# A change to a kernel

A Trainium2 kernel in raw Bass. Each change is traced through the code before it is run; then its result is given, and at the end why.

## The inputs

From the reference program:

~~~python
kernel_name = 'mk_dlrm_tower_d1_rec_r8_135d03'
~~~

The reference program's inputs, by name, type and shape:

~~~text
dense_ctx: float32 [1024, 16]
ids: int32 [1024, 50]
tbl_0: float32 [1000, 300]
tbl_1: float32 [12500, 300]
tbl_2: float32 [1000, 300]
tbl_3: float32 [1000, 300]
tbl_4: float32 [1250, 300]
tbl_5: float32 [12500, 300]
tbl_6: float32 [1250, 300]
tbl_7: float32 [1000, 300]
tbl_8: float32 [1250, 300]
tbl_9: float32 [12500, 300]
tbl_10: float32 [1000, 300]
tbl_11: float32 [12500, 300]
tbl_12: float32 [1250, 300]
tbl_13: float32 [1250, 300]
tbl_14: float32 [1250, 300]
tbl_15: float32 [1250, 300]
tbl_16: float32 [1000, 300]
tbl_17: float32 [1000, 300]
tbl_18: float32 [12500, 300]
tbl_19: float32 [1000, 300]
tbl_20: float32 [1000, 300]
tbl_21: float32 [1000, 300]
tbl_22: float32 [1250, 300]
tbl_23: float32 [1000, 300]
tbl_24: float32 [1000, 300]
tbl_25: float32 [1000, 300]
tbl_26: float32 [1250, 300]
tbl_27: float32 [1000, 300]
tbl_28: float32 [12500, 300]
tbl_29: float32 [1000, 300]
tbl_30: float32 [1000, 300]
tbl_31: float32 [1250, 300]
tbl_32: float32 [1000, 300]
tbl_33: float32 [1000, 300]
tbl_34: float32 [1000, 300]
tbl_35: float32 [1250, 300]
tbl_36: float32 [1250, 300]
tbl_37: float32 [1250, 300]
tbl_38: float32 [1000, 300]
tbl_39: float32 [1250, 300]
tbl_40: float32 [1000, 300]
tbl_41: float32 [1250, 300]
tbl_42: float32 [1250, 300]
tbl_43: float32 [1250, 300]
tbl_44: float32 [1000, 300]
tbl_45: float32 [1000, 300]
tbl_46: float32 [1250, 300]
tbl_47: float32 [1250, 300]
tbl_48: float32 [1250, 300]
tbl_49: float32 [1250, 300]
r_label_embedding: float32 [1024, 200, 300]
W_top1: float32 [216, 512]
b_top1: float32 [512]
W_top2: float32 [512, 256]
b_top2: float32 [256]
W_top3: float32 [256, 1]
L0_rec_w1: float32 [300, 8]
L0_rec_b1: float32 [8]
L0_rec_w2: float32 [8, 1]
L0_rec_w3: float32 [300, 8]
L0_rec_b3: float32 [8]
L0_rec_w4: float32 [8, 1]
L0_rec_w5: float32 [600, 300]
L0_rec_b5: float32 [300]
L0_rec_w6: float32 [300, 300]
L0_rec_b6: float32 [300]
L0_rec_w7: float32 [44850, 300]
L0_rec_b7: float32 [300]
L0_rec_w8: float32 [600, 300]
L0_rec_b8: float32 [300]
L0_rec_v: float32 [300, 4]
~~~

## The kernel

This version passes the check below. Parts that the changes do not touch are left out, as marked.

~~~python
from contextlib import ExitStack
import numpy as np
import concourse.bass as bass
from concourse import mybir
F32 = mybir.dt.float32
I32 = mybir.dt.int32
ALU = mybir.AluOpType
ACT = mybir.ActivationFunctionType
AX_X = mybir.AxisListType.X
P = 128
BATCH, FIELDS, EMB, LABELS, RANK, HIDDEN = 1024, 50, 300, 200, 4, 8
CTX, TOP1, TOP2 = 16, 512, 256
TILES = BATCH // P
PAD = float(-2 ** 32 + 1)
DISTANCES = EMB // 2
FINE = 5
COARSE = DISTANCES // FINE
THIRD = P // 3
LEFT = EMB - 2 * P - THIRD
PARTS = [(0, COARSE), (2, 1), (3, COARSE // 3), (1, COARSE)]
PART_AT = [0, 30, 31, 41]
FOLDED = (FINE + 1) // 2
ODD = COARSE * LEFT
PHASE_ROWS = [P, P, 2 * ODD, 3 * THIRD]
UNITS = sum(n for _, n in PARTS)
CHUNKS = UNITS * FINE
STAGGER = PART_AT[3]
STARTS = [UNITS * (t // 2) + STAGGER * (t % 2) for t in range(TILES)]
ENDS = [at + UNITS for at in STARTS]
TOTAL = ENDS[-1]
RING = 3
W7_RING = 4
PLACES = 3
HH = 448
FG = 5
NFG = FIELDS // FG
HALF = 2 * FG
HALVES = NFG
SLAB = 8
SLABS = LABELS // SLAB
SLOTS = 4
X_SLOTS = FIELDS // SLAB
END_SLOTS = X_SLOTS + SLOTS
OUT8 = 2
Z_RING = 3
DIAGS = 10
JUNK = 3
LAB_FIELDS = SLOTS * SLAB
QC, QCN = 120, 2 * EMB // 120
EC, ECN = 100, EMB // 100
ZW = LABELS + CTX
ZC, ZCN = ZW // 2, 2
M1, M2 = TOP1 // P, TOP2 // P
CONSTS, FOLD_CONSTS = 8, 6
CHAIN = 8
HEAD_ABS = 2 * FG
NA = 30
GROUPS = [range(NA), range(NA, FIELDS)]
BY_DVE = [range(22, NA), range(40, FIELDS)]
BY_PE = [range(22), range(NA, 40)]
# ... lines 61 to 63 left out
def active(u):
    return sorted((t for t in range(TILES) if STARTS[t] <= u < ENDS[t]), key=lambda t: t % 2)
def part_of(u):
    return sum(u % UNITS >= at for at in PART_AT) - 1
def part_count(u):
    return u // UNITS * len(PARTS) + part_of(u)
def phase_of(u):
    return PARTS[part_of(u)][0], u % UNITS - PART_AT[part_of(u)]
def rows_of(u):
    return PHASE_ROWS[phase_of(u)[0]]
def chunks_of(u):
    return FOLDED if phase_of(u)[0] == 2 else FINE
CHUNKS_IN_ROUND = sum(chunks_of(u) for u in range(UNITS))
def chunks_before(u):
    return u // UNITS * CHUNKS_IN_ROUND + sum(chunks_of(v) for v in range(u % UNITS))
def shifts_of(u):
    return FOLDED if phase_of(u)[0] == 2 else FINE
def fills_of(u):
    return (shifts_of(u) + 1) // 2
def begins_part(u):
    return u % UNITS in PART_AT
def fills_up_to(u):
    return sum(fills_of(v) for v in range(u + 1) if begins_part(v))
def slots_of(u):
    slots = [t % 2 for t in active(u)]
    return slots[0], len(slots)
def hh_at(t):
    return t % 2 * 2 + t // 2 % 2
def gathers(t, j=0):
    alone = t % 2 == 0 and j == NFG - 1
    return 16 * FG * (t // 2 + 1 - alone)
def wsums_before(t):
    return sum(DVE0) + (t - 1) * 2 * FIELDS if t else 0
COST = {"dots": 40, "wsums": 45, "slab": 32, "mask": 15, "normalise": 8, "pooled": 9}
CROSS, UNIT, GATHER, LOAD_W7, LOAD_SLAB = (0, 8, 14), (0, 29, 57), 70, 20, 33
FIRST_SLABS = 58
FIRST_CROSS, GATHERED, FIRST_GATHER, PACE = 45, -230, 63, 75
def plan():
    before, items, tail = [], [[] for _ in range(TOTAL)], []
# ... lines 103 to 115 left out
    def slot_free(n):
        if switch is not None and n >= switch:
            if n < switch + X_SLOTS:
                return weighed[TILES - 1, HALVES - 1]
            return slab_end[n - END_SLOTS]
        return slab_end[n - SLOTS] if n >= SLOTS else weighed.get((1, HALVES - 1), 1e9)
    while c < TOTAL or len(slab_end) < len(slabs):
# ... lines 123 to 159 left out
        if item:
            left = sum(COST[kind] for kind, t, _ in dots + rest if t == rest[0][1])
            urgent = held or left > (STARTS[rest[0][1]] - 9 - u) * (UNIT[2] - CROSS[2]) * 0.8
        if item and at <= now and (urgent or nslab >= wanted or slab_at > now):
            pass
        elif slab and slab_at <= now and (nslab < wanted + 4 or c == TOTAL):
            item = slab
        elif not (item and at <= now):
            now = min(when for when in (1e9 if held else due, at, slab_at) if when > now)
            continue
        here.append(item)
# ... lines 171 to 190 left out
        if kind == "wsums":
            weighed[t, h] = now
            if t + 1 < TILES and (t + 1, h) not in landed:
                gather_end = max(gather_end, now) + GATHER
                landed[t + 1, h] = gather_end + 25
        if kind == "pooled" and t == TILES - 1:
            switch = (nslab + 2 * SLOTS - 1) // SLOTS * SLOTS
    loads = [load[1:] for load in sorted(loads, key=lambda load: load[0])]
# ... lines 199 to 208 left out
BEFORE, ITEMS, TAIL, POOL_TICKS, LOADS, SWITCH = plan()
LABELLED = {item[1]: u for u in range(TOTAL) for item in ITEMS[u] if item[::2] == ("slab", SLABS - 1)}
BY_POOL = [(TILES - 1) * SLABS + s for s in range(1, SLABS, 3)]
TAIL = [(kind, t, s) for kind, t, s in TAIL if t * SLABS + s not in BY_POOL]
assert all((kind, t * SLABS + s) != ("slab", n) for n in BY_POOL for u in ITEMS for kind, t, s in u)
FIRST_SLABS_OF_Z = -(-ZC // SLAB)
FIRST_SUMS = sum(n % SLABS < FIRST_SLABS_OF_Z for n in BY_POOL)
FIRST_Z_SUMS = SLAB * FIRST_SUMS
WARM_ROWS, WARM_COLS = 24, 200
ROWS_OF = {"dots": HALF, "slab": SLAB}
ROWS_BEFORE, _rows = {}, JUNK
for _item in [("dots", 0, h) for h in range(HALVES)] + BEFORE + [i for u in ITEMS for i in u] + TAIL:
    ROWS_BEFORE[_item] = _rows
    _rows += ROWS_OF.get(_item[0], 0)
QUEUED_ROWS = _rows
FIRST_Z_ROWS = max(ROWS_BEFORE[item] for item in TAIL
                   if item[1] == TILES - 1 and item[2] < FIRST_SLABS_OF_Z) + SLAB
def slab_slot(n):
    if n < SWITCH:
        return n % SLOTS, n // SLOTS + 1
    turn, slot = divmod(n - SWITCH + SLOTS, END_SLOTS)
    return slot, turn + (SWITCH // SLOTS if slot < SLOTS else 1)
def schedule():
    at = {}
    for u in range(1, TOTAL):
        if begins_part(u):
            first = u - (9 if phase_of(u)[0] == 2 else 5)
            for n in range(fills_of(u)):
                at[(first + n) * FINE + 2] = ("fill", u, n)
    for t in range(TILES):
        if t:
            at[(STARTS[t] - 7) * FINE + 2] = ("qt", t, 0)
            at[(STARTS[t] - 6) * FINE + 2] = ("h", t, 0)
        if ENDS[t] < TOTAL:
# ... lines 243 to 247 left out
    for t in range(TILES):
        tick = (LABELLED.get(t, TOTAL) + 1) * FINE + 2
        taken = sorted(at)
        while any(tick - 4 < k < tick + 19 for k in taken):
# ... lines 252 to 255 left out
        for n, name in enumerate(tops):
            at[tick + 4 * n] = (name, t, 0)
    end = [("f7t", TILES - 1, 0), ("out8", TILES - 1, 0)] + [(name, t, 0) for t in late for name in (last_tops if t == TILES - 1 else tops)]
    copies = {}
    for tick, (name, of, n) in sorted(at.items()):
        if name == "f7t":
            copies.setdefault(tick - 2, []).append(("f7s", of, 0))
        if name == "fill" and phase_of(of)[0] >= 2:
            copies.setdefault(tick - 2, []).append(("dup", of, n))
        copies.setdefault(tick + (2 if name == "fill" else 3), []).append((name, of, n))
    return at, end, copies
BURSTS, END_BURSTS, COPIES = schedule()
def dlrm_tower(nc, ids, tables, labels, ctx_in, w_score, b_rep, w5, w6, b7_in, w7, w8a_in, w8b,
               v_i, v_j, top1, bias1, top2, bias2, top3, ident_in, y_out):
    with ExitStack() as ctx:
        def sb(name, shape, dt=F32):
            return ctx.enter_context(nc.sbuf_tensor(name, shape, dt))
        def ps(name, shape):
            return ctx.enter_context(nc.psum_tensor(name, shape, F32))
        def sem(name):
            return ctx.enter_context(nc.semaphore(name))
        ident = sb("ident", [P, P])
        w5_sb = sb("w5_sb", [QC + 1, QCN, EMB])
        w68 = sb("w68", [EC + 1, ECN, EMB])
        w8_sb = sb("w8_sb", [EC + 1, ECN, EMB])
        top1_sb = sb("top1_sb", [ZC, ZCN, TOP1])
        bias1_sb = sb("bias1_sb", [P, M1])
# ... lines 283 to 306 left out
        small = sb("small", [P, EMB])
        qt = big[:, 0:QCN * P]
        f7t, ht = (big[:, n * ECN * P:(n + 1) * ECN * P] for n in range(2))
        ones = big[96:P, (QCN - 1) * P:2 * ECN * P]
# ... lines 311 to 319 left out
        def early(rows, *dims):
            n = int(np.prod(dims))
            at[0] += n
            view = lab_flat[0:rows, LAB_FIELDS * EMB - at[0]:LAB_FIELDS * EMB - at[0] + n]
            return view.rearrange("p (a b) -> p a b", a=dims[0]) if len(dims) == 2 else view
        score_w = early(HIDDEN, 2, EMB + 1)
        score_v = early(HIDDEN, 2, P)
        w6t = early(EC, ECN, EMB + 1)
        w8a = early(EC, ECN, EMB)
        b7 = early(EC + 1, ECN, EC + 1)
        junk = sb("junk", [P, JUNK, EMB], mybir.dt.bfloat16)
        waste = sb("waste", [P, 2, EMB], mybir.dt.bfloat16)
        z = sb("z", [P, Z_RING, ZW])
        context = sb("context", [P, TILES, CTX])
        acc = ps("acc", [P, 3, 512])
        coarse = ps("coarse", [P, 2, 512])
        misc = ps("misc", [P, 512])
        heads = ps("heads", [P, 2, 512])
        h1_banks = [acc[:, 0, 0:P], acc[:, 1, 0:P], acc[:, 2, 0:P], coarse[:, 0, 0:P]]
        h2_banks = [misc[:, 0:P], coarse[:, 1, 0:P]]
        score_consts = sem("score_consts")
        fold_consts = sem("fold_consts")
# ... lines 342 to 362 left out
        cross_ready = sem("cross_ready")
# ... lines 364 to 366 left out
        coarse_ready = sem("coarse_ready")
        fine_ready = sem("fine_ready")
        chunk_ready = sem("chunk_ready")
        unit_used = sem("unit_used")
        pe_step = sem("pe_step")
        copied = sem("copied")
        out8_ready = sem("out8_ready")
        slab_loaded = [sem(f"slab_loaded{i}") for i in range(END_SLOTS)]
        y_stored = sem("y_stored")
        multiplied = sem("multiplied")
        sums_done = sem("sums_done")
        copy_ready = sem("copy_ready")
        context_ready = sem("context_ready")
        v_rows = prod[:].rearrange("p r m b -> p (r m b)")[:, 0:2 * CHUNKS * RANK].rearrange(
            "p (two n) -> p two n", two=2)
        label_rows = labels.rearrange("(t p) k e -> t p (k e)", p=P)
        def row_of(t, n):
            return lab[:, n, :] if t == 1 and n < LAB_FIELDS else x[:, n, :]
        def slab_place(slot):
            if slot < SLOTS:
                return lab[:, slot * SLAB:(slot + 1) * SLAB, :]
            return x[:, (slot - SLOTS) * SLAB:(slot - SLOTS + 1) * SLAB, :]
        row8 = heads[:, :, EMB + 1:EMB + 1 + EMB // 2]
        def hh_cols(u, start, *tail):
            tiles = active(u)
            cols = hh[:, bass.ds(hh_at(tiles[0]), 1), bass.ds(start, 1)]
            step = hh_at(tiles[-1]) - hh_at(tiles[0])
            return bass.AP(tensor=cols.tensor, offset=cols.offset,
                           ap=[list(cols.ap[0]), [max(step, 1) * HH, len(tiles)]]
                           + [list(dim) for dim in tail])
        HEAD_BURSTS = [("qt", 0, 0), ("h", 0, 0)] + [("fill", 0, n) for n in range(fills_of(0))]
        steps_in_order = HEAD_BURSTS + [BURSTS[tick] for tick in sorted(BURSTS)] + END_BURSTS
        Z_TURNED = {t: 3 + steps_in_order.index(("zt", t, 0)) for t in range(TILES - 1)}
        Q_TURNED = {t: 3 + steps_in_order.index(("qt", t, 0)) for t in range(TILES)}
        class Steps:
            def __init__(self):
                self.pe = self.copied = self.fine = self.out8 = 0
            def copy(self, name, u, n):
                if name == "fill":
                    self.fine += 1
                elif name == "out8":
                    self.out8 += 1
                elif name == "dup":
                    self.copied += (1 + (phase_of(u)[0] == 2)) * len(range(2 * n, min(2 * n + 2, shifts_of(u))))
                else:
                    self.copied += {"f7s": 1, "qt": 2, "h": 2, "f7t": 2, "zt": 1, "h1": M1, "h2": M2,
                                    "y": 1, "z_first": 1, "h1_first": 0, "z_rest": 1, "h1_rest": M1,
                                    "h2_rest": M2}[name]
        block = ctx.enter_context(nc.Block())
        @block.sync
        def _(sp):
            sp.dma_start(ids_sb[:, 0, :], ids[0:P, :]).then_inc(first_ids, 16)
            sp.dma_start(score_w, w_score).then_inc(score_consts, 16)
            sp.dma_start(score_v, b_rep).then_inc(score_consts, 16)
            sp.dma_start(v_rows[:, 0, :], v_i).then_inc(g_consts, 16)
            sp.dma_start(v_rows[:, 1, :], v_j).then_inc(g_consts, 16)
            sp.dma_start(ident[:], ident_in).then_inc(ident_loaded, 16)
            last = ECN - 1
            for dst, src in ((w6t, w6), (w8a, w8a_in), (w8_sb[0:EC], w8b[0:EC]), (b7[0:EC], b7_in[0:EC]),
                             (w8_sb[EC:EC + 1, last, :], w8b[EC:EC + 1, last, :]),
                             (b7[EC:EC + 1, last, :], b7_in[EC:EC + 1, last, :])):
                sp.dma_start(dst, src).then_inc(fold_consts, 16)
            last = QCN - 1
            for dst, src in ((w5_sb[0:QC], w5[0:QC]), (w5_sb[QC:QC + 1, last, :], w5[QC:QC + 1, last, :]),
                             (top1_sb[:], top1), (top2_sb[:], top2), (bias1_sb[:], bias1),
                             (bias2_sb[:], bias2), (top3_sb[:], top3), (context[:], ctx_in)):
                sp.dma_start(dst, src).then_inc(consts, 16)
            for kind, n in LOADS:
                if kind == "w7":
# ... lines 436 to 445 left out
                elif SWITCH <= n < SWITCH + X_SLOTS:
                    sp.wait_ge(wsum_done, wsums_before(TILES))
                else:
                    held = n - SLOTS if n < SWITCH else n - END_SLOTS
                    if held in BY_POOL:
                        sp.wait_ge(sums_done, SLAB * (BY_POOL.index(held) + 1))
                    else:
                        sp.wait_ge(rows_done, ROWS_BEFORE["slab", held // SLABS, held % SLABS] + SLAB)
                sp.dma_start(slab_place(slot).rearrange("p k e -> p (k e)"),
# ... lines 455 to 457 left out
        def _(pool):
# ... lines 459 to 461 left out
            def gather(t, n):
                pool.indirect_dma_start(
                    out=row_of(t, n), out_offset=None, in_=tables[n],
                    in_offset=bass.IndirectOffsetOnAxis(ap=ids_sb[:, t, n:n + 1], axis=0)
                ).then_inc(landed_alone[n % FG] if t == 0 and n // FG == NFG - 1 else gathered[t % 2][n // FG], 16)
            for n in range(FIELDS):
                gather(0, n)
            pool.wait_ge(ids_loaded, 16)
            pool.wait_ge(copied, ECN + 1)
            for n in range(LAB_FIELDS):
                gather(1, n)
# ... lines 473 to 476 left out
            for t in range(2, TILES):
                for n in range(FIELDS):
                    if t > 2 and n % FG == 0 or t == 2 and n >= LAB_FIELDS and (n == LAB_FIELDS or n % FG == 0):
                        pool.wait_ge(wsum_done, wsums_before(t - 1) + 2 * FG * (n // FG + 1))
                    gather(t, n)
# ... lines 482 to 493 left out
        def _(dve):
# ... lines 495 to 498 left out
            dve.wait_ge(filled, 2)
            dve.wait_ge(copied, 1)
            def make_g():
                dve.wait_ge(g_consts, 32)
                dve.tensor_tensor(v_rows[:, 0, :], v_rows[:, 0, :], v_rows[:, 1, :],
                                  ALU.mult).then_inc(g_ready, 1)
                dve.wait_ge(g_ready, 1)
                dve.tensor_reduce(g_all[:], v_rows[:, 0, :].rearrange("p (n r) -> p n r", r=RANK),
                                  AX_X, ALU.add).then_inc(g_ready, 1)
            def row(count, in0, in1, out, parts=1):
                dve.wait_ge(rows_done, count - JUNK + 1)
                unused = junk[:, count % JUNK, :]
                if parts > 1:
                    unused, in0 = (v.rearrange("p (h e) -> p h e", h=parts) for v in (unused, in0))
                dve.scalar_tensor_tensor(unused, in0, 1.0, in1, ALU.mult, ALU.mult,
                                         accum_out=out).then_inc(rows_done, 1)
            def dots(t, half):
                alone = t == 0 and half == NFG - 1
                if not alone:
                    dve.wait_ge(gathered[t % 2][half], gathers(t, half))
                for i in range(HALF):
                    n, head = (half * HALF + i) // 2, i % 2
                    if alone and head == 0:
                        dve.wait_ge(landed_alone[n % FG], 16)
                    row(ROWS_BEFORE["dots", t, half] + i, row_of(t, n), heads[:, head, 0:EMB],
                        score[:, t % 2, head, n:n + 1])
            def then(t, k):
                dve.wait_ge(chain, CHAIN0 + (t - 1) * CHAIN + k)
            def mask(t):
                dve.wait_ge(abs_done, FIELDS * (t + 1))
                dve.tensor_scalar(empty[:], absum[:, t % 2, :], 0.0, None, ALU.is_equal).then_inc(chain, 1)
                dve.wait_ge(exp1_done, 2 * (t + 2))
                then(t, 1)
                dve.memset(rsum, 0.0).then_inc(chain, 1)
                for head in range(2):
                    dve.copy_predicated(score[:, t % 2, head, :], empty[:], pads[:]).then_inc(chain, 1)
                then(t, 4)
                dve.tensor_reduce(top, score[:, t % 2], AX_X, ALU.max).then_inc(chain, 1)
                then(t, 5)
                dve.tensor_scalar(ntop, top, -1.0, None, ALU.mult).then_inc(ntop_ready, 1)
            def normalise(t):
                dve.wait_ge(exp2_done, 2 * (t + 2))
                dve.reciprocal(rsum, exsum).then_inc(chain, 1)
                then(t, 6)
                for head in range(2):
                    dve.tensor_scalar(ex[:, head, :], ex[:, head, :], rsum[:, head:head + 1], None,
                                      ALU.mult).then_inc(chain, 1)
                then(t, 8)
            def weigh(t, k, n, head, part):
                if k < 4:
                    dve.tensor_scalar(part, row_of(t, n), ex[:, head, n:n + 1], None,
                                      ALU.mult).then_inc(wsum_done, 1)
                else:
                    dve.wait_ge(wsum_done, wsums_before(t) + k - 3)
                    dve.scalar_tensor_tensor(part, row_of(t, n), ex[:, head, n:n + 1], part,
                                             ALU.mult, ALU.add).then_inc(wsum_done, 1)
            def wsums(t, half):
                for k in range(half * HALF, (half + 1) * HALF):
                    weigh(t, k, k // 2, k % 2, qa[:, k // 2 % 2, k % 2, :])
            def pooled(t):
                dve.wait_ge(wsum_done, wsums_before(t + 1))
                dve.wait_ge(pe_step, Q_TURNED[t - 1])
                dve.tensor_tensor(q[:].rearrange("p (h e) -> p h e", h=2), qa[:, 0], qa[:, 1],
                                  ALU.add).then_inc(q_ready, 1)
                dve.wait_ge(q_ready, t + 1)
# ... lines 564 to 577 left out
            def first_group():
                dve.memset(columns[:, 2:4, :], 0.0).then_inc(chain, 1)
                first_top(0, top_a, 1)
                dve.tensor_scalar(ntop, top_a, -1.0, None, ALU.mult).then_inc(ntop_ready, 1)
            def weigh_first(i):
                n, head = BY_DVE[0][i // 2], i % 2
                if i == 0:
                    dve.wait_ge(exp2_done, 2)
                part = qa[:, i // 2 % 2, head, :]
                if i < 4:
                    dve.tensor_scalar(part, x[:, n, :], ex[:, head, n:n + 1], None,
                                      ALU.mult).then_inc(wsum_done, 1)
                else:
                    dve.wait_ge(wsum_done, i - 3)
                    dve.scalar_tensor_tensor(part, x[:, n, :], ex[:, head, n:n + 1], part,
                                             ALU.mult, ALU.add).then_inc(wsum_done, 1)
            def second_group():
# ... lines 595 to 616 left out
                for i in range(DVE0[1]):
                    n, head = BY_DVE[1][i // 2], i % 2
                    part = sums[i // 2 % 2][:, head, :]
                    if i < 4:
                        dve.tensor_scalar(part, x[:, n, :], ex[:, head, n:n + 1], None,
                                          ALU.mult).then_inc(wsum_done, 1)
                    else:
                        dve.wait_ge(wsum_done, DVE0[0] + i - 3)
                        dve.scalar_tensor_tensor(part, x[:, n, :], ex[:, head, n:n + 1], part,
                                                 ALU.mult, ALU.add).then_inc(wsum_done, 1)
                dve.wait_ge(diag_used, PE0[0])
                dve.tensor_tensor(qa[:, 0], qa[:, 0], acc[:, 1:3, 0:EMB], ALU.add).then_inc(first_sums, 1)
                dve.wait_ge(first_sums, 2)
                dve.wait_ge(wsum_done, sum(DVE0))
# ... lines 631 to 636 left out
                dve.wait_ge(diag_used, sum(PE0))
                dve.tensor_tensor(sums[1], qa[:, 0], coarse[:, :, 0:EMB], ALU.add).then_inc(q_ready, 1)
                dve.wait_ge(q_ready, 1)
            def cross(u):
                if begins_part(u):
                    dve.wait_ge(fine_ready, fills_up_to(u))
                dve.wait_ge(coarse_ready, u + 1)
                if u >= RING:
                    dve.wait_ge(unit_used, u - RING + 1)
                rows, chunks = rows_of(u), chunks_of(u)
                slot, n = slots_of(u)
                window = coarse[0:rows, u % 2, slot * P:(slot + n) * P]
                window = bass.AP(tensor=window.tensor, offset=window.offset,
                                 ap=[list(window.ap[0]), [0, chunks], [1, n * P]])
# ... lines 651 to 653 left out
            def add_context(t):
                if t >= Z_RING:
                    dve.wait_ge(pe_step, Z_TURNED[t - Z_RING])
                    dve.wait_ge(y_stored, 16 * (t - Z_RING + 1))
                dve.tensor_copy(z[:, t % Z_RING, LABELS:ZW], context[:, t, :]).then_inc(context_ready, 1)
# ... lines 659 to 701 left out
            take(BEFORE)
            for u in range(TOTAL):
                cross(u)
                take(ITEMS[u])
            take(TAIL)
        @block.tensor
        def _(pe):
            steps = Steps()
            def done(ins):
                ins.then_inc(pe_step, 1)
                steps.pe += 1
            def after_copies():
                pe.wait_ge(copied, steps.copied)
                if steps.fine:
                    pe.wait_ge(fine_ready, steps.fine)
                if steps.out8:
                    pe.wait_ge(out8_ready, steps.out8)
            def turn_coarse(u):
                pe.wait_ge(picked_ready, u + 1)
                if phase_of(u)[0] == 2:
                    pe.wait_ge(half_picked, u // UNITS + 1)
                if u >= 2:
                    pe.wait_ge(cross_ready, u - 1)
                rows = rows_of(u)
                for t in active(u):
                    last = pe.transpose(coarse[0:rows, u % 2, t % 2 * P:(t % 2 + 1) * P],
                                        picked[:, u % RING, t % 2, 0:rows], ident[:])
                last.then_inc(coarse_ready, 1)
            def turn_fine(u, n):
                phase, _ = phase_of(u)
                rows = PHASE_ROWS[phase]
                for m in range(2 * n, min(2 * n + 2, shifts_of(u))):
                    for t in active(u):
                        dst = misc[0:rows, (m % 2 * 2 + t % 2) * P:(m % 2 * 2 + t % 2 + 1) * P]
                        if phase < 2:
                            start = (EMB, P)[phase] - m
                            last = pe.transpose(dst, hh[:, hh_at(t), start:start + P], ident[:])
                        else:
                            last = pe.transpose(dst, dup[:, m % 2, t % 2, 0:rows], ident[:])
                done(last)
            def scratch(t):
                return acc[:, t % 3, :]
            def turn_q(t):
                pe.wait_ge(q_ready, t + 1)
                for c in range(QCN):
                    dst = scratch(t)[0:QC, c * P:(c + 1) * P] if c < 4 else misc[0:QC, 0:P]
                    last = pe.transpose(dst, q[:, c * QC:(c + 1) * QC], ident[:])
                done(last)
            def make_h(t):
                dst = scratch(t)[:, 0:EMB]
                for c in range(QCN):
                    rows = QC + (c == QCN - 1)
                    last = pe.matmul(dst, qt[0:rows, c * P:(c + 1) * P], w5_sb[0:rows, c, :],
                                     start=c == 0, stop=c == QCN - 1)
                done(last)
            def turn_f7(t):
                for c in range(ECN):
                    pe.transpose(scratch(t)[0:EC, c * P:(c + 1) * P], f7s[:, c * EC:(c + 1) * EC], ident[:])
                for c in range(ECN):
                    last = pe.transpose(misc[0:EC, c * P:(c + 1) * P],
                                        hh[:, hh_at(t), c * EC:(c + 1) * EC], ident[:])
                done(last)
            def make_out8(t):
                dst = scratch(t)[:, 0:EMB]
                for c in range(ECN):
                    pe.matmul(dst, f7t[0:EC, c * P:(c + 1) * P], w8_sb[0:EC, c, :], start=c == 0, stop=False)
                for c in range(ECN):
                    rows = EC + (c == ECN - 1)
                    last = pe.matmul(dst, ht[0:rows, c * P:(c + 1) * P], w68[0:rows, c, :],
                                     start=False, stop=c == ECN - 1)
                done(last)
            def turn_z(t):
                pe.wait_ge(rows_done, ROWS_BEFORE["slab", t, SLABS - 1] + SLAB)
                pe.wait_ge(context_ready, t + 1)
                for c in range(ZCN):
                    last = pe.transpose(misc[0:ZC, c * P:(c + 1) * P], z[:, t % Z_RING, c * ZC:(c + 1) * ZC], ident[:])
                done(last)
            def make_h1(bank):
                for m in range(M1):
                    for c in range(ZCN):
                        last = pe.matmul(acc[:, bank, m * P:(m + 1) * P], top1_sb[:, c, m * P:(m + 1) * P],
                                         zt[:, c * P:(c + 1) * P], start=c == 0, stop=c == ZCN - 1)
                done(last)
            def make_h2():
                for m in range(M2):
                    for c in range(M1):
                        last = pe.matmul(misc[:, m * P:(m + 1) * P], top2_sb[:, c, m * P:(m + 1) * P],
                                         h1t[:, c * P:(c + 1) * P], start=c == 0, stop=c == M1 - 1)
                done(last)
            def turn_part(c, done_rows, sums):
                t = TILES - 1
                pe.wait_ge(rows_done, done_rows)
                pe.wait_ge(sums_done, sums)
                pe.wait_ge(context_ready, TILES)
                done(pe.transpose(misc[0:ZC, c * P:(c + 1) * P], z[:, t % Z_RING, c * ZC:(c + 1) * ZC], ident[:]))
            def h1_part(c):
                for m in range(M1):
                    last = pe.matmul(h1_banks[m], top1_sb[:, c, m * P:(m + 1) * P], zt[:, c * P:(c + 1) * P],
                                     start=c == 0, stop=c == ZCN - 1)
                    if c:
                        done(last)
            def make_h2_rest():
                for c in range(M1):
                    pe.wait_ge(copied, steps.copied - M1 + c + 1)
                    for m in range(M2):
                        last = pe.matmul(h2_banks[m], top2_sb[:, c, m * P:(m + 1) * P],
                                         h1t[:, c * P:(c + 1) * P], start=c == 0, stop=c == M1 - 1)
                done(last)
            def keep_warm():
                rows = QUEUED_ROWS
                for n in range(rows - WARM_ROWS, rows):
                    pe.wait_ge(rows_done, n)
                    pe.matmul(coarse[:, 1, 0:WARM_COLS], ident[0:EC, :], w68[0:EC, 0, 0:WARM_COLS],
                              start=True, stop=True)
            def make_y():
                for c in range(M2):
                    last = pe.matmul(misc[0:1, 0:P], top3_sb[:, c:c + 1], h2t[:, c * P:(c + 1) * P],
                                     start=c == 0, stop=c == M2 - 1)
                done(last)
            def burst(name, of, n, bank):
                if name == "f7t":
                    steps.copy("f7s", of, n)
                if name == "h2_rest":
                    make_h2_rest()
                    steps.copy(name, of, n)
                    return
                if name == "fill" and phase_of(of)[0] >= 2:
                    steps.copy("dup", of, n)
                after_copies()
                if name == "fill":
                    turn_fine(of, n)
                elif name == "qt":
                    turn_q(of)
                elif name == "h":
                    make_h(of)
                elif name == "f7t":
                    turn_f7(of)
                elif name == "out8":
                    make_out8(of)
                elif name == "zt":
                    turn_z(of)
                elif name == "h1":
                    make_h1(bank)
                elif name == "h2":
                    make_h2()
                elif name == "y":
                    make_y()
                elif name == "z_first":
                    turn_part(0, FIRST_Z_ROWS, FIRST_Z_SUMS)
                elif name == "h1_first":
                    h1_part(0)
                    keep_warm()
                elif name == "z_rest":
                    turn_part(1, QUEUED_ROWS, SLAB * len(BY_POOL))
                elif name == "h1_rest":
                    h1_part(1)
                steps.copy(name, of, n)
            pe.wait_ge(score_consts, 32)
            for head in range(2):
                last = pe.matmul(heads[:, head, 0:EMB + 1], score_v[:, head, :], score_w[:, head, :],
                                 start=True, stop=True)
            done(last)
            pe.wait_ge(fold_consts, 16 * FOLD_CONSTS)
            pe.wait_ge(filled, 2)
            for m in range(ECN):
                cols = EC + (m == ECN - 1)
                for c in range(ECN):
                    last = pe.matmul(acc[0:cols, m, 0:EMB], w6t[:, c, m * EC:m * EC + cols], w8a[:, c, :],
                                     start=c == 0, stop=m < ECN - 1 and c == ECN - 1)
            for c in range(ECN):
                rows = EC + (c == ECN - 1)
                last = pe.matmul(acc[0:EC + 1, ECN - 1, 0:EMB], b7[0:rows, c, :], w8_sb[0:rows, c, :],
                                 start=False, stop=c == ECN - 1)
            done(last)
            steps.copied += ECN + 1
            pe.wait_ge(copied, steps.copied)
            for group, sums in enumerate((acc[:, 1:3], coarse)):
                for i in range(PE0[group]):
                    n, head = BY_PE[group][i // 2], i % 2
                    k = sum(PE0[:group]) + i
                    pe.wait_ge(diag_ready, k + 1)
                    pe.matmul(sums[:, head, 0:EMB], diag[:, k % DIAGS, :], x[:, n, :],
                              start=i < 2, stop=i >= PE0[group] - 2).then_inc(diag_used, 1)
            pe.wait_ge(ident_loaded, 16)
            pe.wait_ge(consts, 16 * CONSTS)
            def unread(times, bank):
                for _ in range(times):
                    pe.matmul(bank, ident[0:EC, :], w68[0:EC, 0, 0:EMB], start=True, stop=True)
            unread(1, misc[:, 0:EMB])
            for name, of, n in HEAD_BURSTS:
                burst(name, of, n, 0)
                unread({"qt": 2, "h": 2}.get(name, 0), acc[:, 1, 0:EMB])
            for u in range(2):
                turn_coarse(u)
            unread(2, acc[:, 1, 0:EMB])
            for u in range(TOTAL):
                rows, chunks, tiles = rows_of(u), chunks_of(u), active(u)
                pe.wait_ge(w7_loaded[u % W7_RING], 16 * (u // W7_RING + 1))
                for m in range(FINE):
                    if m < chunks:
                        pe.wait_ge(chunk_ready, chunks_before(u) + m + 1)
                        for t in tiles:
                            last = pe.matmul(acc[:, t % 3, 0:EMB],
                                             prod[0:rows, u % RING, m, t % 2 * P:(t % 2 + 1) * P],
                                             w7_sb[0:rows, u % W7_RING, m * EMB:(m + 1) * EMB],
                                             start=u == STARTS[t] and m == 0,
                                             stop=u == ENDS[t] - 1 and m == chunks - 1)
                        if m == chunks - 1:
                            last.then_inc(unit_used, 1)
                    if m == 0 and u + 2 < TOTAL:
                        turn_coarse(u + 2)
                    if u * FINE + m in BURSTS:
                        name, of, n = BURSTS[u * FINE + m]
                        burst(name, of, n, (max(t for t in range(TILES) if STARTS[t] <= u) + 1) % 3)
            for name, of, n in END_BURSTS:
                burst(name, of, n, TILES % 3)
        @block.scalar
        def _(act):
            steps = Steps()
            def turned():
                steps.pe += 1
                act.wait_ge(pe_step, steps.pe)
            def copy(out, in_, func=ACT.Copy, **kw):
                act.activation(out, in_, func, **kw).then_inc(copied, 1)
            def pick_window(u):
                phase, k = phase_of(u)
                slot, n = slots_of(u)
                out = picked[:, u % RING, slot:slot + n, :]
                if phase < 2:
                    cols = hh_cols(u, P * phase + FINE * k + 1, [1, P])
                elif phase == 2:
                    cols = hh_cols(u, 2 * P + THIRD + 1, [FINE, COARSE], [1, LEFT])
                    half = out[:, :, ODD:2 * ODD].rearrange("p t (k n) -> p t k n", k=COARSE)
                    out = out[:, :, 0:ODD].rearrange("p t (k n) -> p t k n", k=COARSE)
                else:
                    cols = hh_cols(u, 2 * P + 3 * FINE * k + 1, [FINE, 3], [1, THIRD])
                    out = out[:, :, 0:3 * THIRD].rearrange("p t (k n) -> p t k n", k=3)
                if u >= RING:
                    act.wait_ge(coarse_ready, u - RING + 1)
                act.activation(out, cols, ACT.Copy).then_inc(picked_ready, 1)
                if phase == 2:
                    act.activation(half, cols, ACT.Copy).then_inc(half_picked, 1)
            def repeat_fine(u, n):
                phase, _ = phase_of(u)
                slot, tiles = slots_of(u)
                start, width = ((2 * P + THIRD, LEFT), (2 * P, THIRD))[phase - 2]
                times = (COARSE, 3)[phase - 2]
                for m in range(2 * n, min(2 * n + 2, shifts_of(u))):
                    cols = hh_cols(u, start - m, [0, times], [1, width])
                    copy(dup[:, m % 2, slot:slot + tiles, 0:times * width].rearrange(
                        "p t (k n) -> p t k n", k=times), cols)
                    if phase == 2:
                        copy(dup[:, m % 2, slot:slot + tiles, ODD:2 * ODD].rearrange(
                            "p t (k n) -> p t k n", k=times), hh_cols(u, start - FOLDED - m, [0, times], [1, width]))
            def copy_fine(u, n):
                rows = rows_of(u)
                slot, tiles = slots_of(u)
                ms = range(2 * n, min(2 * n + 2, shifts_of(u)))
                made = misc[0:rows, 0:len(ms) * 2 * P].rearrange("p (m b) -> p m b", b=2 * P)
                act.activation(fine[0:rows, part_count(u) % PLACES, ms[0]:ms[-1] + 1,
                                    slot * P:(slot + tiles) * P],
                               made[:, :, slot * P:(slot + tiles) * P], ACT.Copy).then_inc(fine_ready, 1)
            def respond(name, of, n, bank):
                made = steps.copied
                if name == "h1_first":
                    return
                if name == "f7s":
                    act.wait_ge(unit_used, ENDS[of])
                    copy(f7s, acc[:, of % 3, 0:EMB])
                elif name == "dup":
                    repeat_fine(of, n)
                else:
                    turned()
                if name == "fill":
                    copy_fine(of, n)
                elif name == "qt":
                    copy(qt[0:QC, 0:4 * P], acc[0:QC, of % 3, :])
                    copy(qt[0:QC, 4 * P:5 * P], misc[0:QC, 0:P])
                elif name == "h":
                    copy(hh[:, hh_at(of), 0:EMB], acc[:, of % 3, 0:EMB])
                    copy(hh[:, hh_at(of), EMB:HH], acc[:, of % 3, 0:HH - EMB])
                    act.wait_ge(copied, made + 2)
                elif name == "f7t":
                    copy(f7t[0:EC, :], acc[0:EC, of % 3, 0:ECN * P])
                    copy(ht[0:EC, :], misc[0:EC, 0:ECN * P])
                elif name == "out8":
                    if of >= OUT8:
                        act.wait_ge(rows_done, ROWS_BEFORE["slab", of - OUT8, SLABS - 1] + SLAB)
                    act.activation(out8[:, of % OUT8, :], acc[:, of % 3, 0:EMB],
                                   ACT.Copy).then_inc(out8_ready, 1)
                elif name == "zt":
                    copy(zt, misc[0:ZC, 0:ZCN * P])
                elif name == "h1":
                    for m in range(M1):
                        copy(h1t[:, m * P:(m + 1) * P], acc[:, bank, m * P:(m + 1) * P], ACT.Relu,
                             bias=bias1_sb[:, m:m + 1])
                elif name == "z_first":
                    copy(zt[:, 0:P], misc[0:ZC, 0:P])
                elif name == "z_rest":
                    copy(zt[:, P:2 * P], misc[0:ZC, P:2 * P])
                elif name == "h1_rest":
                    for m in range(M1):
# ... lines 1004 to 1009 left out
                elif name == "h2":
                    for m in range(M2):
                        copy(h2t[:, m * P:(m + 1) * P], misc[:, m * P:(m + 1) * P], ACT.Relu,
                             bias=bias2_sb[:, m:m + 1])
                elif name == "y":
                    if of:
                        act.wait_ge(y_stored, 16 * of)
                    copy(z[0:1, of % Z_RING, 0:P], misc[0:1, 0:P])
                    act.wait_ge(copied, made + 1)
                    act.dma_start(y_out[of * P:(of + 1) * P, :].rearrange("b o -> o b"),
                                  z[0:1, of % Z_RING, 0:P]).then_inc(y_stored, 16)
                steps.copy(name, of, n)
            def sum_abs(t, n):
                if t == 0 and n // FG == NFG - 1:
                    act.wait_ge(landed_alone[n % FG], 16)
                else:
                    act.wait_ge(gathered[t % 2][n // FG], gathers(t, n // FG))
                if FIELDS * t + n >= 2:
                    act.wait_ge(abs_done, FIELDS * t + n - 1)
                act.activation(waste[:, n % 2, :], row_of(t, n), ACT.Abs,
                               accum_out=absum[:, t % 2, n:n + 1]).then_inc(abs_done, 1)
            def sum_rows(n):
                act.wait_ge(multiplied, n + 1)
                slot, _ = slab_slot(BY_POOL[n])
                for k in range(SLAB):
                    column = BY_POOL[n] % SLABS * SLAB + k
                    product = slab_place(slot)[:, k, :]
                    act.activation(product, product, ACT.Copy,
                                   accum_out=z[:, (TILES - 1) % Z_RING, column:column + 1]).then_inc(sums_done, 1)
            def exp_scores(t, fields=range(FIELDS)):
                act.wait_ge(rows_done, ROWS_BEFORE["dots", t, fields[-1] // FG] + HALF)
                for head in range(2):
                    scores = score[:, t % 2, head, fields[0]:fields[-1] + 1]
                    act.activation(scores, scores, ACT.Exp,
                                   bias=score_b[:, head:head + 1]).then_inc(exp1_done, 1)
            def exp_softmax(t):
                act.wait_ge(ntop_ready, t + 2)
                for head in range(2):
                    act.activation(ex[:, head, :], score[:, t % 2, head, :], ACT.Exp,
                                   bias=ntop[:, head:head + 1],
                                   accum_out=exsum[:, head:head + 1]).then_inc(exp2_done, 1)
            def exp_first(group):
# ... lines 1052 to 1058 left out
                for head in range(2):
                    act.activation(ex[:, head, lo:hi], score[:, 0, head, lo:hi], ACT.Exp,
                                   bias=ntop[:, head:head + 1],
                                   accum_out=(exsum if group else exsum_a)[:, head:head + 1]
                                   ).then_inc(exp2_done, 1)
            def make_diags(group, some):
                for i in some:
                    n, head = BY_PE[group][i // 2], i % 2
                    k = sum(PE0[:group]) + i
                    if k >= DIAGS:
                        act.wait_ge(diag_used, k - DIAGS + 1)
                    act.activation(diag[:, k % DIAGS, :], ident[:], ACT.Copy,
                                   scale=ex[:, head, n:n + 1]).then_inc(diag_ready, 1)
            turned()
            copy(score_b[:], heads[:, :, EMB])
            act.wait_ge(copied, 1)
            def abs_group(j):
                for n in range(j * FG, (j + 1) * FG):
                    sum_abs(0, n)
# ... lines 1078 to 1080 left out
            for m in range(ECN):
                cols = EC + (m == ECN - 1)
                copy(w68[0:cols, m, :], acc[0:cols, m, 0:EMB])
            steps.copied += ECN + 1
            act.wait_ge(copied, steps.copied)
            for j in range(3, NA // FG):
                abs_group(j)
# ... lines 1088 to 1092 left out
            for i, j in enumerate(late):
                make_diags(0, range(PE0[0] * i // (len(late) + 1), PE0[0] * (i + 1) // (len(late) + 1)))
                abs_group(j)
            exp_scores(0, GROUPS[1])
            made = PE0[0] * len(late) // (len(late) + 1)
            make_diags(0, range(made, made + 4))
            exp_first(1)
            make_diags(0, range(made + 4, PE0[0]))
            act.wait_ge(chain, 16)
            make_diags(1, range(PE0[1]))
            for n in range(HEAD_ABS // 2):
                sum_abs(1, n)
            for name, of, n in HEAD_BURSTS:
                respond(name, of, n, 0)
                if name == "qt":
                    for n in range(HEAD_ABS // 2, HEAD_ABS):
                        sum_abs(1, n)
# ... lines 1110 to 1114 left out
            for u in range(TOTAL):
# ... lines 1116 to 1118 left out
                for m in range(FINE):
                    if m < chunks_of(u):
                        chunk = prod[0:rows, u % RING, m, slot * P:(slot + n) * P]
                        pair = u % UNITS * FINE + m
                        act.activation(chunk, chunk, ACT.Copy,
                                       scale=g_all[0:rows, pair:pair + 1]).then_inc(chunk_ready, 1)
                    if m == 1 and u + RING < TOTAL:
                        pick_window(u + RING)
                    tick = u * FINE + m
                    for name, of, i in COPIES.get(tick, ()):
                        respond(name, of, i, (max(t for t in range(TILES) if STARTS[t] <= u) + 1) % 3)
                    for name, t, i in POOL_TICKS.get(tick, ()):
                        if name == "abs":
                            sum_abs(t, i)
# ... lines 1133 to 1137 left out
            for name, of, n in END_BURSTS:
                for summed in {"zt": range(2), "z_first": range(2, FIRST_SUMS),
                               "z_rest": range(FIRST_SUMS, len(BY_POOL))}.get(name, ()):
                    sum_rows(summed)
                respond(name, of, n, TILES % 3)
# ... lines 1143 to 1156 left out
_OUT = ((BATCH, 1), "float32")
def kernel(**inputs):
# ... lines 1159 to 1166 left out
    def pair_rows(idx):
        out = np.zeros((UNITS, FINE, P, RANK), np.float32)
        out[once] = a["L0_rec_v"][idx[once]]
        return out.transpose(2, 0, 1, 3).reshape(P, -1)
    def split(w, rows):
        return w.reshape(-1, rows, w.shape[-1]).transpose(1, 0, 2)
    def columns(b, rows):
        return b.reshape(-1, rows).T
    def with_row(w, b):
        out = np.zeros((w.shape[0] + 1, *w.shape[1:]), np.float32)
        out[:-1], out[-1, -1] = w, b
        return out
    b7 = np.zeros((EC + 1, ECN, EC + 1), np.float32)
    b7[:EC, :, EC] = columns(a["L0_rec_b7"], EC)
    b7[EC, ECN - 1, EC] = 1.0
    w_score = np.stack([np.concatenate([a["L0_rec_w1"], a["L0_rec_b1"][None]]).T,
                        np.concatenate([a["L0_rec_w3"], a["L0_rec_b3"][None]]).T], 1)
    v_score = np.stack([np.repeat(a["L0_rec_w2"], P, 1), np.repeat(a["L0_rec_w4"], P, 1)], 1)
    arrays = {
# ... lines 1186 to 1189 left out
        "w5": with_row(split(a["L0_rec_w5"], QC), a["L0_rec_b5"]),
        "w6t": split(np.concatenate([a["L0_rec_w6"].T, a["L0_rec_b6"][:, None]], 1), EC), "b7": b7,
        "w7": w7.reshape(UNITS, P, -1),
        "w8a": split(a["L0_rec_w8"][:EMB], EC),
        "w8b": with_row(split(a["L0_rec_w8"][EMB:], EC), a["L0_rec_b8"]),
        "v_i": pair_rows(lo), "v_j": pair_rows(hi),
        "top1": split(a["W_top1"], ZC),
# ... lines 1197 to 1202 left out
    for name, array in arrays.items():
        array = np.ascontiguousarray(array)
        sent[f"in_{name}"] = array
        aps[name] = nc.dram_tensor(f"in_{name}", array.shape, mybir.dt.from_np(array.dtype),
                                   kind="ExternalInput").ap()
    shape, dtype = _OUT
    y = nc.dram_tensor("out_y", shape, mybir.dt.from_np(np.dtype(dtype)), kind="ExternalOutput").ap()
# ... lines 1210 to 1216 left out
~~~

## The check

Each version is built for the chip and then run in the instruction-level simulator with its race detector on. The run must end, and the outputs must be finite and agree with the reference within bounds. A version can fail by a data race, a semaphore race, a deadlock, NaN or inf, wrong values, a read of memory that it has not written, or a refusal by the build. The simulator fills memory that was never written with NaN and refuses most reads of bytes that still belong to an earlier tile. The race detector takes semaphore waits and drains, with what follows from them, as order. Queue order serves between TensorE's matmuls and transposes, except in the row-tile case below; on another engine it does not order a compute instruction's write after an earlier compute instruction's read, whatever the distance. It also counts as data races, when nothing orders them, two engines on one PSUM bank and 32-partition quadrant, reads included; two matmuls from different row tiles of one tiling mode into one bank and quadrant; and two Pool instructions in which different Q7 cores both read or both write the same 16 partitions, the cores being counted from each operand's start partition. A wait on an engine's compute instruction covers its earlier compute instructions. Most reads of SBUF or PSUM bytes last written under another tensor's name are refused, padding included.

## Change 1, to the kernel above

~~~diff
--- before.py
+++ after.py
@@ -398,6 +398,8 @@
         steps_in_order = HEAD_BURSTS + [BURSTS[tick] for tick in sorted(BURSTS)] + END_BURSTS
         Z_TURNED = {t: 3 + steps_in_order.index(("zt", t, 0)) for t in range(TILES - 1)}
         Q_TURNED = {t: 3 + steps_in_order.index(("qt", t, 0)) for t in range(TILES)}
+        def fill_bank(u, n):
+            return (misc[:], acc[:, 1, :], acc[:, 2, :])[n % 3 if u == 0 else 0]
         class Steps:
             def __init__(self):
                 self.pe = self.copied = self.fine = self.out8 = 0
@@ -732,7 +734,7 @@
                 rows = PHASE_ROWS[phase]
                 for m in range(2 * n, min(2 * n + 2, shifts_of(u))):
                     for t in active(u):
-                        dst = misc[0:rows, (m % 2 * 2 + t % 2) * P:(m % 2 * 2 + t % 2 + 1) * P]
+                        dst = fill_bank(u, n)[0:rows, (m % 2 * 2 + t % 2) * P:(m % 2 * 2 + t % 2 + 1) * P]
                         if phase < 2:
                             start = (EMB, P)[phase] - m
                             last = pe.transpose(dst, hh[:, hh_at(t), start:start + P], ident[:])
@@ -827,7 +829,12 @@
                     return
                 if name == "fill" and phase_of(of)[0] >= 2:
                     steps.copy("dup", of, n)
-                after_copies()
+                if name == "fill" and of == 0:
+                    pe.wait_ge(copied, steps.copied)
+                    if n >= 3:
+                        pe.wait_ge(fine_ready, n - 2)
+                else:
+                    after_copies()
                 if name == "fill":
                     turn_fine(of, n)
                 elif name == "qt":
@@ -886,14 +893,15 @@
             pe.wait_ge(consts, 16 * CONSTS)
             def unread(times, bank):
                 for _ in range(times):
-                    pe.matmul(bank, ident[0:EC, :], w68[0:EC, 0, 0:EMB], start=True, stop=True)
-            unread(1, misc[:, 0:EMB])
+                    pe.matmul(bank, ident[0:EC, :], w68[0:EC, 0, 0:2 * P], start=True, stop=True)
+            spare = coarse[:, 1, 2 * P:4 * P]
+            unread(2, misc[:, 0:2 * P])
             for name, of, n in HEAD_BURSTS:
                 burst(name, of, n, 0)
-                unread({"qt": 2, "h": 2}.get(name, 0), acc[:, 1, 0:EMB])
+                unread({"qt": 2, "h": 2}.get(name, 0), spare)
             for u in range(2):
                 turn_coarse(u)
-            unread(2, acc[:, 1, 0:EMB])
+            unread(3, spare)
             for u in range(TOTAL):
                 rows, chunks, tiles = rows_of(u), chunks_of(u), active(u)
                 pe.wait_ge(w7_loaded[u % W7_RING], 16 * (u // W7_RING + 1))
@@ -957,7 +965,7 @@
                 rows = rows_of(u)
                 slot, tiles = slots_of(u)
                 ms = range(2 * n, min(2 * n + 2, shifts_of(u)))
-                made = misc[0:rows, 0:len(ms) * 2 * P].rearrange("p (m b) -> p m b", b=2 * P)
+                made = fill_bank(u, n)[0:rows, 0:len(ms) * 2 * P].rearrange("p (m b) -> p m b", b=2 * P)
                 act.activation(fine[0:rows, part_count(u) % PLACES, ms[0]:ms[-1] + 1,
                                     slot * P:(slot + tiles) * P],
                                made[:, :, slot * P:(slot + tiles) * P], ACT.Copy).then_inc(fine_ready, 1)
~~~

### Trace

1. The hunks, in order.
   - `fill_bank(u, n)`: new helper. It gives misc, acc bank 1 or acc bank 2 for u == 0, and misc otherwise.
   - `turn_fine`: the transposes go to `fill_bank(u, n)`.
   - `burst`: fills of unit 0 wait on `copied`, and on `fine_ready` only if n >= 3. Everything else still calls `after_copies()`.
   - `unread`: the moving operand becomes 256 columns of w68. There are two calls' worth into `misc[:, 0:256]`. The dummies after qt and h, and three after the first two `turn_coarse`, go to `spare = coarse[:, 1, 256:512]` instead of acc bank 1.
   - `copy_fine`: ACT reads from `fill_bank(u, n)`.

2. Loop values. Part 0 has 30 units, so `phase_of(0) = (0, 0)`, `shifts_of(0) = 5`, `fills_of(0) = 3`. HEAD_BURSTS is qt, h, fill 0, fill 1, fill 2. `schedule` adds fills only from u = 1, so unit 0 fills occur here alone. `active(0) = [0]` because STARTS[1] = 41. Fill 0 goes to misc, fill 1 to acc bank 1, fill 2 to acc bank 2. The branch `n >= 3` never runs.

3. Does dropping the `fine_ready` wait let a fill overwrite a bank that ACT still reads? Each of the three fills has its own bank, so no fill meets an earlier fill's reader.
   - misc: its earlier reader is the ACT copy `qt[0:QC, 4 * P:5 * P]`. `steps.copied` already includes 2 for qt and 2 for h, and `pe.wait_ge(copied, steps.copied)` covers it.
   - The next writer of misc, acc 1 or acc 2 through a later burst runs `after_copies()`, where `steps.fine` is at least 3.

4. Are acc banks 1 and 2 still being read by DVE when fills 1 and 2 write them? Group 0's sums are read by `dve.tensor_tensor(qa[:, 0], qa[:, 0], acc[:, 1:3, 0:EMB], ALU.add)`. After it DVE waits `first_sums` 2 and later increments `q_ready`. PE's `turn_q(0)` waits `q_ready` 1 before any fill, and a wait on an engine's compute instruction covers its earlier compute instructions. ACT's earlier w68 copies from acc were waited for through `copied`. Tile 0 accumulates into acc bank 0, and tile 1 takes bank 1 only from unit 41. These banks are free.

5. Do write and read addresses match? For fill 1, m = 2 writes columns 0:128 and m = 3 writes 256:384. `made` is viewed as two blocks of 256, and slot 0, tiles 1 reads columns 0:128 of each. For fill 2, m = 4 writes 0:128, and one block is read. No unwritten PSUM column is read. The ACT read follows `turned()`, which waits for that fill's `pe_step`. The fills write 128 rows, as `rows_of(0) = 128`.

6. `unread` operands: `ident[0:100]` and `w68[0:EC, 0, 0:256]` give K = 100, M = 128, N = 256. That is inside one bank, and w68 was waited for. The output spans all 128 partitions. The two into misc come before turn_q on the same PE queue. Closed for legality.

7. The spare dummies after qt and h. The DVE read of coarse is `dve.tensor_tensor(sums[1], qa[:, 0], coarse[:, :, 0:EMB], ALU.add).then_inc(q_ready, 1)`. The dummies follow `turn_q(0)`'s wait on `q_ready` 1, so that read has finished. The next reader of coarse is `cross`, whose first calls wait for `coarse_ready`. These four dummies come earlier on the PE queue than the increments, so they are ordered before.

8. The three spare dummies after the loop `for u in range(2): turn_coarse(u)`. `turn_coarse(0)` writes coarse bank 0 and raises `coarse_ready` to 1. `turn_coarse(1)` writes coarse bank 1, columns 0:128, all four quadrants, and raises it to 2. Then `unread(3, spare)` writes coarse bank 1, columns 256:512, all four quadrants, with no increment. Who reads bank 1 next? `cross(1)`: its window is `coarse[0:rows, u % 2, ...]` with u = 1, rows 128.

9. What orders `cross(1)` after those dummies? Its visible waits are `dve.wait_ge(coarse_ready, u + 1)`, that is 2, met by the transposes issued before the dummies; no `fine_ready` wait, as unit 1 begins no part; and no `unit_used` wait, since 1 < RING = 3. Earlier on DVE, `cross(0)` waits `fine_ready` 3 and `coarse_ready` 1. Fine copies depend on PE steps before `turn_coarse(0)`. None covers the dummies.

10. Could an order come indirectly? The first PE increment after the dummies is `coarse_ready` 3, from `turn_coarse(2)`, inside unit 0 after the chunk 0 matmul. That matmul waits for `chunk_ready` 1, hence for `cross(0)`. On DVE only `cross(2)` waits for 3. Lines 651 to 653 of `cross` and the body of `take` are left out, but the printed helpers for dots, slab-free items and wsums wait on gathers, `rows_done`, `wsum_done`, `abs_done`, `exp1_done`, `exp2_done` or `chain`; `pooled` waits `Q_TURNED[t - 1]`, a step already past. In the reverse direction, PE waits for nothing from `cross(1)` before the dummies. `turn_coarse` applies a `cross_ready` wait only from u = 2.

11. Do disjoint columns save it? The PSUM page of the Trainium skill says engines must be kept apart by bank and quadrant rather than by address, and that disjoint columns still collide. The check counts such a pair as a data race. The old target, acc bank 1, had no DVE reader at that point; this one does.

12. Remaining places: the spare matmul's start flag clears bits in bank 1 but not the transposed data, so values of unit 1 would stay. No wait was made circular; the waits added are weaker than before.

13. Weighing: the fill bank rotation closes. The dummies moved into coarse bank 1 after `turn_coarse(1)` are unordered with DVE's `cross(1)` read of that bank. The forecast is a data race through a PSUM bank conflict. The only reservation is an unseen wait in the omitted lines.

Verdict before the run: it fails with a data race (chance of passing: 7 in 100).

### Result

The version failed with a data race.

~~~text
PsumBankConflict: PSUM bank conflict (core 0): DVE READ(coarse) and the earlier PE WRITE(coarse) both use PSUM bank 4, partitions 0-31, and nothing orders them: the earlier instruction is PE instruction #104 and engine DVE is only synchronized with PE instructions through #101.
Prior Instruction I-10237 :  PE Matmult out=[dt.float32@coarse_set+768:[[1024, 128], [1, 256]]] in=[dt.float32@w68_set:[[900, 100], [1, 256]], dt.float32@ident_set:[[128, 100], [1, 128]]] start_tensor_calc=True stop_tensor_calc=True tile_size=(128, 128) tile_position=(0, 0) 
Current Instruction I-2806 : DVE TensorTensor wait:S[coarse_ready]>=2 out=[dt.float32@prod_set+1280:[[3840, 128], [256, 5], [1, 128]]] in=[dt.float32@fine_set:[[3840, 128], [256, 5], [1, 128]], dt.float32@coarse_set+512:[[1024, 128], [0, 5], [1, 128]]] op=AluOpType.mult  update:S[cross_ready]++1
~~~

## Trying a fix

Steps 8 to 10 found this. PE #104, at coarse+768, is the last of the three dummies from `unread(3, spare)`; DVE's wait `coarse_ready>=2` covers PE only through #101. A repair needs a bank without a pending reader; acc bank 0 keeps the dummies in place.

~~~diff
--- before.py
+++ after.py
@@ -902,5 +902,5 @@
             for u in range(2):
                 turn_coarse(u)
-            unread(3, spare)
+            unread(3, acc[:, 0, 0:2 * P])
             for u in range(TOTAL):
                 rows, chunks, tiles = rows_of(u), chunks_of(u), active(u)
~~~

Acc bank 0 was last read by ACT's two copies for h, which the unit 0 fills wait for through `copied`. Tile 0's first matmul follows on the PE queue with start set and overwrites all 300 columns, and ACT reads the bank only after `unit_used`. Fills 1 and 2 keep banks 1 and 2. No wait, count or allocation changes. A left-out reader or a hidden fault in the fill rotation is the remaining risk, and it looks small. Chance of passing: 93 in 100.

The patched version passed the check.

The run confirms that moving only the last three dummies ends the reported conflict and that no second fault shows; the patched version was not run on a chip. The patch cures the fault with no added wait. The try says that a repair needs a bank without a pending reader, which is too narrow: dummies issued into `spare` before `turn_coarse(1)` would be covered by `coarse_ready` 2. That order was not run. It gives up `spare` for these three, while the four dummies after qt and h keep it. The fill rotation passed only together with the other hunks, and its `n >= 3` branch stays untested, because n stops at 2.

## Why change 1 failed

The rule is the check's own, and the PSUM page of the Trainium skill gives it too: two engines are kept apart by PSUM bank and quadrant, so disjoint columns do not help, and an increment covers only the instructions up to it. Before the change the two dummies at this place went to acc bank 1, which no engine read at that point.

A chip would be at risk too: the PSUM page measures `PSUM_COLLISION` with wrong read data when two such accesses overlap. Whether they overlap in time here was not run.

The trace in hindsight. Steps 8 to 11 decided it, and they hold.

Two statements are false. Step 1 says of `burst` that "Everything else still calls `after_copies()`", but `h2_rest` returns before that call, as it did before the change. This does not touch the fault. Step 4 says "tile 1 takes bank 1 only from unit 41". `turn_q(1)` and `make_h(1)` write `scratch(1)`, which is acc bank 1, from about unit 34 (STARTS[1] - 7 = 34). That is harmless, since those bursts run `after_copies()`, as step 3 notes.

Step 10 rested partly on left-out lines of `cross` and `take`. The first run settles that doubt: no hidden wait ordered the pair. The patched version bears out the choice of acc bank 0 under the check.

To carry over. When dummy matmuls are moved to another PSUM bank, list every access that another engine makes to the same bank and quadrants, and check that each is ordered against the dummies. A later access must wait, directly or through other waits, for an increment by the dummies or by a later compute instruction or explicit drain on their queue; an earlier access must be finished before the dummies start. Unused columns of a bank and quadrant that another engine reads are free only where such an order exists, as it does for the four dummies after qt and h.
